# A change to a kernel

A Trainium2 kernel in Tile for eight cores. Each change is traced through the code before it is run; then its result is given, and at the end why.

## The kernel

This version passes the check below. Parts that the changes do not touch are left out, as marked.

~~~python
import ml_dtypes
import numpy as np
from contextlib import ExitStack
import concourse.bass as bass
import concourse.tile as tile
from concourse import mybir
F32 = mybir.dt.float32
BF = mybir.dt.bfloat16
HF = mybir.dt.float16
ACT = mybir.ActivationFunctionType
ALU = mybir.AluOpType
AX = mybir.AxisListType
GROUPS = [list(range(8))]
D = 256
T = 512
# ... lines 16 to 21 stand in the diff
    nc = tc.nc
    out = outs[0]
    pid = nc.sync.partition_id()
    def I(name):
        return ins[name][:]
    es = ExitStack()
    with es:
# ... lines 29 to 45 stand in the diff
        identh_d = nc.inline_tensor(np.eye(128).astype(np.float16), name="identh_c")
        identh = con.tile([128, 128], HF, name="identh")
# ... lines 48 to 80 stand in the diff
            for t in range(n):
                nc.vector.bn_stats(out=st[:, t, :], in_=xt[:, t, :])
            for t in range(n):
                nc.vector.bn_aggr(out=mv[:, t, :], in_=st[:, t, :])
            nc.gpsimd.tensor_scalar(out=rs[:], in0=mv[:, :, 1], scalar1=EPS, scalar2=None, op0=ALU.add)
# ... lines 86 to 93 stand in the diff
                    nc.tensor.transpose(pt[:, kt, t * 128:(t + 1) * 128],
                                        xh[:, t, kt * 128:(kt + 1) * 128], identh[:])
            if ev == "act":
                nc.scalar.copy(dst, pt)
            else:
                nc.vector.tensor_copy(dst, pt)
        def wtrans(pt, st, o0, m, dst, ev=None):
            for kt in range(2):
                for o in range(m):
                    nc.tensor.transpose(pt[:, kt, o * 128:(o + 1) * 128],
                                        st[:, o0 + o, kt * 128:(kt + 1) * 128], ident[:])
            d = dst[:, :, o0 * 128:(o0 + m) * 128]
            if ev == "act":
# ... lines 107 to 212 stand in the diff
            return psS.tile(shape, dt, name="big", tag="s")
        def mi(shape, dt):
            return psM.tile(shape, dt, name="mi", tag="mi")
# ... lines 216 to 387 stand in the diff
        sy.dma_start(rb_r[:], I("L1_ffn_router_b").unsqueeze(0))
        m1 = wab.tile([128, 2, 64, 64], BF, name="m1", tag="wA")
        for kt in range(2):
            sy.dma_start(m1[:, kt], I("L1_ffn_w1")[:, kt * 128:(kt + 1) * 128, :].rearrange("e p h -> p e h"))
        m2 = wab.tile([128, 32, D], BF, name="m2", tag="wB")
        sy.dma_start(m2[:], I("L1_ffn_w2").rearrange("(i a) h d -> (a h) i d", a=2))
        mb1 = late.tile([128, 32], BF, name="mb1")
        with nc.allow_non_contiguous_dma("b"):
            sy.dma_start(mb1[:], I("L1_ffn_b1").rearrange("(i a) h -> (a h) i", a=2))
        s1 = late.tile([128, 2, 2, 512], BF, name="s1")
        s2 = late.tile([128, 2, 4, D], BF, name="s2")
        sb1 = late.tile([128, 2, 4], BF, name="sb1")
# ... lines 400 to 411 left out
        sel_np = np.zeros((128, 32, 128), np.float32)
# ... lines 413 to 418 left out
        pt = psM.tile([128, 2, 16], BF, name="ptg", tag="mi")
        for kt in range(2):
            nc.tensor.transpose(pt[:, kt, :], wg1_st[:, kt * 128:(kt + 1) * 128], ident[0:16, 0:16])
        nc.vector.tensor_copy(wg1T[:], pt[:])
        pt = psM.tile([32, 2, 128], BF, name="ptg2", tag="mi")
# ... lines 424 to 429 left out
        transpose_tok(psM.tile([128, 2, 512], HF, name="pt", tag="mi")[:], xh3, x3T[:])
# ... lines 431 to 433 left out
        for o in range(2):
            pk = psH.tile([128, T], F32, name="pk1", tag="h")
# ... lines 436 to 439 left out
            nmx = wk.tile([128, 1], F32, name="nmx")
# ... lines 441 to 443 left out
        for t in range(NT):
            pv = psO.tile([128, D], F32, name="pv1", tag="o")
# ... lines 446 to 450 left out
        pt = psM.tile([128, 2, NT, 128], BF, name="ptk", tag="mi")
# ... lines 452 to 455 left out
        for o in range(2):
# ... lines 457 to 461 left out
            nc.vector.tensor_tensor(out=tmp[:].rearrange("p h e -> p (h e)"), in0=pkv[:],
                                    in1=blk[:], op=ALU.mult)
            nc.vector.tensor_reduce(pay[:, o, 4:20], tmp[:].rearrange("p h e -> p e h"), axis=AX.X, op=ALU.add)
        every = late.tile([128, 8, 72], F32, name="every")
# ... lines 466 to 468 left out
                                                 remote_sem=recv, repeat="R p f -> S p R f")
            cc.wait_inc(recv, inc, acquire=[every[:]])
        sq = late.tile([128, 2, T], HF, name="sq")
        for o in range(2):
            pq = psH.tile([128, T], F32, name="pq1", tag="h")
# ... lines 474 to 483 stand in the diff
        gh = late.tile([32, T], HF, name="gh")
        nc.vector.memset(gh[:], 1.0)
        pgh = psM.tile([16, T], F32, name="pgh", tag="mi")
        for kt in range(2):
            nc.tensor.matmul(pgh[:], wg1T[:, kt, :], x3T[:, kt, :], start=(kt == 0), stop=(kt == 1))
        nc.vector.tensor_scalar(out=gh[0:16, :], in0=pgh[:], scalar1=bg1[:], scalar2=None, op0=ALU.add)
        gG = late.tile([128, NT, D], F32, name="gG")
        gB = late.tile([128, NT, D], F32, name="gB")
        for t in range(NT):
            pgt = psC.tile([128, D], F32, name="pgt", tag="c")
            nc.tensor.matmul(pgt[:], gh[:, t * 128:(t + 1) * 128], wg2T[:], start=True, stop=True)
            gt = wk.tile([128, D], F32, name="gt")
# ... lines 496 to 499 left out
        ev = every[:].rearrange("p r (o f) -> p r o f", o=2)
# ... lines 501 to 536 left out
        transpose_tok(psM.tile([128, 2, 512], HF, name="pt", tag="mi")[:], og, ogT[:])
        for t in range(NT):
            po = psO.tile([128, D], F32, name="po", tag="o")
# ... lines 540 to 547 left out
        transpose_tok(psM.tile([128, 2, 512], HF, name="pt", tag="mi")[:], xh4, x4T[:])
# ... lines 549 to 552 left out
        for t in range(NT):
# ... lines 554 to 564 left out
            nm = wk.tile([128, 1], F32, name="nm")
            nc.vector.tensor_scalar(out=nm[:], in0=m8[:, 0:1], scalar1=-1.0, scalar2=None, op0=ALU.mult)
            ex = wk.tile([128, 64], F32, name="ex")
            nc.scalar.activation(ex[:], lg[:], ACT.Exp, bias=nm[:])
            mk = wk.tile([128, 64], F32, name="mk")
            nc.vector.tensor_tensor(out=mk[:], in0=lg[:], in1=rep[:], op=ALU.not_equal)
            nc.vector.tensor_tensor(out=ex[:], in0=ex[:], in1=mk[:], op=ALU.mult)
            ssum = wk.tile([128, 1], F32, name="ssum")
            nc.vector.reduce_sum(ssum[:], ex[:], axis=AX.X)
            nc.vector.reciprocal(ssum[:], ssum[:])
            nc.vector.tensor_scalar(out=cw[:, t, :], in0=ex[:], scalar1=ssum[:], scalar2=None, op0=ALU.mult)
        ptc = psM.tile([64, NT, 128], BF, name="ptc", tag="mi")
# ... lines 577 to 583 stand in the diff
                if i < 8:
                    lw = s1[:, i // 4, kt, (i % 4) * 128:(i % 4 + 1) * 128]
                else:
                    lw = m1[:, kt, 2 * (i - 8):2 * (i - 8) + 2, :].rearrange("p a h -> p (a h)")
                nc.tensor.matmul(ph[:], lw, x4T[:, kt, :], start=(kt == 0), stop=(kt == 1))
            if i < 8:
                nc.scalar.activation(hM[:, i, :], ph[:], ACT.Silu, bias=mb1f[:, i:i + 1])
            else:
                pc = psC.tile([128, T], F32, name="pc", tag="c")
                nc.tensor.matmul(pc[:], sel[:, i - 8, :], cwT[:], start=True, stop=True)
                hs = wk.tile([128, T], BF, name="hs")
                nc.scalar.activation(hs[:], ph[:], ACT.Silu, bias=mb1f[:, i:i + 1])
# ... lines 596 to 599 left out
        with tc.collective(replica_groups=GROUPS, shared_outs=[fin[:]], sems=4) as cc:
            incs = []
            for t in range(NT):
                po = psO.tile([128, D], F32, name="po", tag="o")
# ... lines 604 to 608 left out
                incs.append(cc.remote_dma_broadcast_einops(fin[:, t], x4[:, t, :], remote_sem=cc.sems[t],
# ... lines 610 to 614 left out
~~~

## The check

Each version is built for the chip and then run in the instruction-level simulator with its race detector on. The run must end, and the outputs must be finite and agree with the reference within bounds. A version can fail by a data race, a semaphore race, a deadlock, NaN or inf, wrong values, a read of memory that it has not written, or a refusal by the build. The simulator fills memory that was never written with NaN and refuses most reads of bytes that still belong to an earlier tile. Tile gives a tile its slot at its first write; tiles of one tag take their slots in the order in which the code first writes them, while other ready work may be reordered; a deadlock over slots is found when the kernel is built.

## Change 1, to the kernel above

~~~diff
--- before.py
+++ after.py
@@ -16,6 +16,8 @@
 NT = T // 128
 NTOK = 4096
 EPS = 1e-5
+LO = 2.0 ** -60
+HI = 2.0 ** 60
 def input_shard_spec():
     return {}
 def kernel(tc, ins, outs):
@@ -29,17 +31,28 @@
         con = es.enter_context(tc.tile_pool(name="con", bufs=1))
         wab = es.enter_context(tc.tile_pool(name="wab", bufs=1))
         wk = es.enter_context(tc.tile_pool(name="wk", bufs=2))
+        es1 = ExitStack()
         es2 = ExitStack()
-        es2 = ExitStack()
-        att0 = es2.enter_context(tc.tile_pool(name="att0", bufs=1))
         sy = nc.sync
         g = nc.gpsimd
         xo = con.tile([128, NT, D], BF, name="xo")
         sy.dma_start(
             xo[:], I("L0_attn_x")[0, bass.ds(pid * T, T), :].rearrange("(t p) d -> p t d", p=128))
-        xin = att0.tile([128, 32, D], BF, name="xin")
         xv = I("L0_attn_x")[0].rearrange("(t p) d -> p t d", p=128)
-        sy.dma_start(xin[:, 0:4, :], xv[:, 0:4, :])
+        xins = {}
+        def load_x(c):
+            xins[c] = xpool.tile([128, 4, D], BF, name="xin")
+            sy.dma_start(xins[c][:], xv[:, 4 * c:4 * c + 4, :])
+        qkv = es1.enter_context(tc.tile_pool(name="qkv", bufs=1))
+        att0 = es2.enter_context(tc.tile_pool(name="att0", bufs=1))
+        xpool = es2.enter_context(tc.tile_pool(name="xpool", bufs=4))
+        wst = {}
+        for nm, wn in (("k", "L0_attn_Wk"), ("q", "L0_attn_Wq"), ("v", "L0_attn_Wv"), ("o", "L0_attn_Wo")):
+            wst[nm] = att0.tile([128, 2, D], BF, name="wst_" + nm)
+            if nm != "o":
+                sy.dma_start(wst[nm][:], I(wn).rearrange("(o p) d -> p o d", p=128))
+            if nm == "k":
+                load_x(0)
         ident_d = nc.inline_tensor(np.eye(128).astype(ml_dtypes.bfloat16), name="ident_c")
         ident = con.tile([128, 128], BF, name="ident")
         sy.dma_start(ident[:], ident_d[:])
@@ -48,33 +61,27 @@
         sy.dma_start(identh[:], identh_d[:])
         mhalf = con.tile([128, 4], F32, name="mhalf")
         g.memset(mhalf[:], -0.5)
-        wpad = {}
-        bpad = {}
-        for nm in ("k", "q"):
-            wpad[nm] = att0.tile([128, 4, D], BF, name="wst_" + nm)
-            g.memset(wpad[nm][:], 0.0)
-            bpad[nm] = con.tile([128, 4], BF, name="bpad_" + nm)
-            g.memset(bpad[nm][:], 0.0)
+        onesf = con.tile([128, 1], F32, name="onesf")
+        g.memset(onesf[:], 1.0)
+        par_np = np.zeros((128, 2), np.float32)
         for j in range(4):
-            g.memset(bpad["q"][32 * j:32 * j + 1, :], 1.0)
-        wv_st = con.tile([128, 2, D], BF, name="wv_st")
+            for g2 in range(2):
+                par_np[32 * j + 16 * g2:32 * j + 16 * g2 + 16, g2] = 1.0
+        par_d = nc.inline_tensor(par_np, name="par_c")
+        par = con.tile([128, 2], F32, name="par")
+        sy.dma_start(par[:], par_d[:])
+        bqk = con.tile([128, 2, 2], BF, name="bqk")
+        with nc.allow_non_contiguous_dma("bias"):
+            sy.dma_start(bqk[:, 0, :], I("L0_attn_bk").rearrange("(g p) -> p g", p=128))
+            sy.dma_start(bqk[:, 1, :], I("L0_attn_bq").rearrange("(g p) -> p g", p=128))
+        bqkf = con.tile([128, 2, 2], F32, name="bqkf")
+        g.tensor_copy(bqkf[:], bqk[:])
         bv_b = con.tile([128, D], BF, name="bv_b")
-        for nm, wn, bn in (("k", "L0_attn_Wk", "L0_attn_bk"), ("q", "L0_attn_Wq", "L0_attn_bq")):
-            src = I(wn).rearrange("(g j r) d -> j r g d", g=4, j=4)
-            for j in range(4):
-                sy.dma_start(wpad[nm][32 * j + 1:32 * j + 17, :, :], src[j])
-        sy.dma_start(wv_st[:], I("L0_attn_Wv").rearrange("(o p) d -> p o d", p=128))
-        for nm, wn, bn in (("k", "L0_attn_Wk", "L0_attn_bk"), ("q", "L0_attn_Wq", "L0_attn_bq")):
-            bsrc = I(bn).rearrange("(g j r) -> j r g", g=4, j=4)
-            for j in range(4):
-                with nc.allow_non_contiguous_dma("bias"):
-                    sy.dma_start(bpad[nm][32 * j + 1:32 * j + 17, :], bsrc[j])
         sy.dma_start(bv_b[:], I("L0_attn_bv").partition_broadcast(128))
-        for c in range(1, 8):
-            sy.dma_start(xin[:, 4 * c:4 * c + 4, :], xv[:, 4 * c:4 * c + 4, :])
-        ones1 = con.tile([1, 512], HF, name="ones1")
-        g.memset(ones1[:], 1.0)
-        def layernorm(xt, n, xh, rtag="ln"):
+        for c in range(1, 4):
+            load_x(c)
+        ones1 = con.tile([1, 128], HF, name="ones1")
+        def layernorm(xt, n, xh, rtag="ln", eng=None):
             st = wk.tile([128, n, 6], F32, name="st_" + rtag)
             mv = wk.tile([128, n, 2], F32, name="mv_" + rtag)
             rs = wk.tile([128, n], F32, name="rs_" + rtag)
@@ -86,8 +93,8 @@
             rs2 = wk.tile([128, n], F32, name="rs2_" + rtag)
             nc.gpsimd.tensor_tensor(out=rs2[:], in0=rs[:], in1=mhalf[:, 0:n], op=ALU.pow)
             for t in range(n):
-                nc.vector.tensor_scalar(out=xh[:, t, :], in0=xt[:, t, :], scalar1=mv[:, t, 0:1],
-                                        scalar2=rs2[:, t:t + 1], op0=ALU.subtract, op1=ALU.mult)
+                (eng or nc.vector).tensor_scalar(out=xh[:, t, :], in0=xt[:, t, :], scalar1=mv[:, t, 0:1],
+                                                 scalar2=rs2[:, t:t + 1], op0=ALU.subtract, op1=ALU.mult)
         def transpose_tok(pt, xh, dst, n=NT, ev=None):
             for kt in range(2):
                 for t in range(n):
@@ -107,106 +114,110 @@
                 nc.scalar.copy(d, pt)
             else:
                 nc.vector.tensor_copy(d, pt)
-        wqT = con.tile([128, 2, 512], BF, name="wqT")
-        wkT = con.tile([128, 2, 512], BF, name="wkT")
-        wvT = con.tile([128, 2, 256], BF, name="wvT")
+        wqT = att0.tile([128, 2, 256], BF, name="wqT")
+        wkT = att0.tile([128, 2, 256], BF, name="wkT")
+        wvT = att0.tile([128, 2, 256], BF, name="wvT")
         On = con.tile([128, 4, T], HF, name="On")
         x1 = con.tile([128, NT, D], F32, name="x1")
         x2 = con.tile([128, NT, D], F32, name="x2")
-        x3 = con.tile([128, NT, D], F32, name="x3")
+        x3 = x1
         woT = con.tile([128, 4, D], BF, name="woT")
         wqkvT = con.tile([128, 2, 768], BF, name="wqkvT")
         woutT = con.tile([128, 2, D], BF, name="woutT")
         att = es2.enter_context(tc.tile_pool(name="att", bufs=1))
-        xT = att.tile([128, 2, NTOK], HF, name="xT")
+        xT = att.tile([128, 2, NTOK], HF, name="xT", tag="big")
         xoT = att.tile([128, 2, T], HF, name="xoT")
-        kT = att.tile([128, 4, T], HF, name="kT")
-        V = att.tile([128, 32, 16, 32], HF, name="V")
-        qpool = es2.enter_context(tc.tile_pool(name="qpool", bufs=2))
+        qT = qkv.tile([128, 2, NTOK], HF, name="qT")
+        kT = qkv.tile([128, 2, 2, T], HF, name="kT")
+        V = qkv.tile([128, 32, 288], HF, name="V")
         ppool = es2.enter_context(tc.tile_pool(name="ppool", bufs=6))
-        for c in range(8):
-            g.memset(V[:, 4 * c:4 * c + 4, :, :], 0.0)
-            g.memset(V[:, 4 * c:4 * c + 4, :, 0:1], 1.0)
+        okacc = con.tile([128, 256], F32, name="okacc")
+        w1s = wab.tile([128, 3, 2, 1024], BF, name="w1s", tag="wA")
+        w2s = wab.tile([128, 3, 8, D], BF, name="w2s", tag="wB")
+        wo_pad = att0.tile([128, 2, 2, 2, 4, 32], BF, name="wo_pad")
         bsel_np = np.zeros((128, 128), np.float32)
         for j in range(4):
             bsel_np[32 * j, 32 * j:32 * j + 32] = 1.0
         bsel_d = nc.inline_tensor(bsel_np, name="bsel_c")
         bsel = con.tile([128, 128], F32, name="bsel")
-        sy.dma_start(bsel[:], bsel_d[:])
         blk_np = np.zeros((128, 128), np.float32)
         for h in range(8):
             blk_np[16 * h:16 * h + 16, 16 * h:16 * h + 16] = 1.0
         blk_d = nc.inline_tensor(blk_np, name="blk_c")
         blk = con.tile([128, 128], F32, name="blk")
-        sy.dma_start(blk[:], blk_d[:])
-        wo_st = con.tile([128, 2, 4, 4, 32], BF, name="wo_st")
-        g.memset(wo_st[:], 0.0)
-        wo_src = I("L0_attn_Wo").rearrange("(o p) (g j r) -> p o g j r", p=128, g=4, j=4)
-        with nc.allow_non_contiguous_dma("wo"):
-            for o in range(2):
-                for gg in range(4):
-                    sy.dma_start(wo_st[:, o, gg, :, 1:17], wo_src[:, o, gg])
         bo_r = con.tile([1, D], BF, name="bo_r")
-        sy.dma_start(bo_r[:], I("L0_attn_bo").unsqueeze(0))
-        w1s = wab.tile([128, 3, 2, 1024], BF, name="w1s", tag="wA")
-        w2s = wab.tile([128, 3, 8, D], BF, name="w2s", tag="wB")
         b1s = con.tile([128, 3, 8], BF, name="b1s")
-        for e in range(2):
-            sy.dma_start(w1s[:, e], I("L0_ffn_w1")[e].rearrange("(k p) h -> p k h", p=128))
-            sy.dma_start(w2s[:, e], I("L0_ffn_w2")[e].rearrange("(k p) h -> p k h", p=128))
-            with nc.allow_non_contiguous_dma("b"):
-                sy.dma_start(b1s[:, e, :], I("L0_ffn_b1")[e].rearrange("(k p) -> p k", p=128))
-        sy.dma_start(w1s[:, 2], I("L0_ffn_sw1").rearrange("(k p) h -> p k h", p=128))
-        sy.dma_start(w2s[:, 2], I("L0_ffn_sw2").rearrange("(k p) h -> p k h", p=128))
-        with nc.allow_non_contiguous_dma("b"):
-            sy.dma_start(b1s[:, 2, :], I("L0_ffn_sb1").rearrange("(k p) -> p k", p=128))
         b1f = con.tile([128, 3, 8], F32, name="b1f")
-        g.tensor_copy(b1f[:], b1s[:])
         b2r = con.tile([1, 3, D], BF, name="b2r")
-        sy.dma_start(b2r[:, 0:2, :], I("L0_ffn_b2").unsqueeze(0))
-        sy.dma_start(b2r[:, 2, :], I("L0_ffn_sb2").unsqueeze(0))
         gw = con.tile([128, 2, 2], BF, name="gw")
-        with nc.allow_non_contiguous_dma("gw"):
-            for e in range(2):
-                sy.dma_start(gw[:, e, :], I("L0_ffn_gate_w")[e].rearrange("(k p) -> p k", p=128))
         gwb = con.tile([128, 2, 2, 128], BF, name="gwb")
-        ones128 = con.tile([128, 128], BF, name="ones128")
-        g.memset(ones128[:], 1.0)
         gwf = con.tile([128, 2, 2], F32, name="gwf")
-        g.tensor_copy(gwf[:], gw[:])
-        for e in range(2):
-            for kt in range(2):
-                g.tensor_scalar(out=gwb[:, e, kt, :], in0=ones128[:], scalar1=gwf[:, e, kt:kt + 1],
-                                scalar2=(1.0 if e == 0 else -1.0), op0=ALU.mult, op1=ALU.mult)
-        wqkv_st = con.tile([128, 6, D], BF, name="wqkv_st")
-        sy.dma_start(wqkv_st[:], I("L1_attn_w_qkv").rearrange("(o p) d -> p o d", p=128))
-        wout_st = con.tile([128, 2, D], BF, name="wout_st")
-        sy.dma_start(wout_st[:], I("L1_attn_w_out").rearrange("(o p) d -> p o d", p=128))
+        wqkv_st = att0.tile([128, 6, D], BF, name="wqkv_st")
+        wout_st = att0.tile([128, 2, D], BF, name="wout_st")
         wg1_st = con.tile([16, D], BF, name="wg1_st")
-        sy.dma_start(wg1_st[:], I("L1_attn_w_g1"))
         wg1T = con.tile([128, 2, 16], BF, name="wg1T")
         wg2_st = con.tile([128, 2, 32], BF, name="wg2_st")
-        g.memset(wg2_st[:], 0.0)
-        sy.dma_start(wg2_st[:, :, 0:16], I("L1_attn_w_g2").rearrange("(o p) r -> p o r", p=128))
-        with nc.allow_non_contiguous_dma("b"):
-            sy.dma_start(wg2_st[:, :, 16:17], I("L1_attn_b_g2").rearrange("(o p r) -> p o r", p=128, r=1))
         wg2T = con.tile([32, D], BF, name="wg2T")
         bg1 = con.tile([16, 1], BF, name="bg1")
         bq1 = con.tile([128, 2], BF, name="bq1")
-        with nc.allow_non_contiguous_dma("b"):
-            sy.dma_start(bg1[:], I("L1_attn_b_g1").unsqueeze(1))
-            sy.dma_start(bq1[:], I("L1_attn_b_qkv")[0:256].rearrange("(o p) -> p o", p=128))
         bq1f = con.tile([128, 2], F32, name="bq1f")
-        g.tensor_copy(bq1f[:], bq1[:])
         bv1_b = con.tile([128, D], BF, name="bv1_b")
-        sy.dma_start(bv1_b[:], I("L1_attn_b_qkv")[512:768].partition_broadcast(128))
         lng_b = con.tile([128, D], BF, name="lng_b")
-        sy.dma_start(lng_b[:], I("L1_attn_ln_g").partition_broadcast(128))
         lnb_b = con.tile([128, D], BF, name="lnb_b")
-        sy.dma_start(lnb_b[:], I("L1_attn_ln_b").partition_broadcast(128))
         bout_r = con.tile([1, D], BF, name="bout_r")
-        sy.dma_start(bout_r[:], I("L1_attn_b_out").unsqueeze(0))
-        psS = es2.enter_context(tc.tile_pool(name="psS", bufs=3, space=bass.MemoryType.PSUM))
+        def more_loads():
+            g.memset(okacc[:], 0.0)
+            g.memset(ones1[:], 1.0)
+            sy.dma_start(bsel[:], bsel_d[:])
+            sy.dma_start(wst["o"][:], I("L0_attn_Wo").rearrange("(o p) d -> p o d", p=128))
+            sy.dma_start(blk[:], blk_d[:])
+            sy.dma_start(bo_r[:], I("L0_attn_bo").unsqueeze(0))
+            sy.dma_start(wqkv_st[:], I("L1_attn_w_qkv").rearrange("(o p) d -> p o d", p=128))
+            sy.dma_start(wout_st[:], I("L1_attn_w_out").rearrange("(o p) d -> p o d", p=128))
+            for e in range(2):
+                sy.dma_start(w1s[:, e], I("L0_ffn_w1")[e].rearrange("(k p) h -> p k h", p=128))
+                sy.dma_start(w2s[:, e], I("L0_ffn_w2")[e].rearrange("(k p) h -> p k h", p=128))
+                with nc.allow_non_contiguous_dma("b"):
+                    sy.dma_start(b1s[:, e, :], I("L0_ffn_b1")[e].rearrange("(k p) -> p k", p=128))
+            sy.dma_start(w1s[:, 2], I("L0_ffn_sw1").rearrange("(k p) h -> p k h", p=128))
+            sy.dma_start(w2s[:, 2], I("L0_ffn_sw2").rearrange("(k p) h -> p k h", p=128))
+            with nc.allow_non_contiguous_dma("b"):
+                sy.dma_start(b1s[:, 2, :], I("L0_ffn_sb1").rearrange("(k p) -> p k", p=128))
+            sy.dma_start(b2r[:, 0:2, :], I("L0_ffn_b2").unsqueeze(0))
+            sy.dma_start(b2r[:, 2, :], I("L0_ffn_sb2").unsqueeze(0))
+            with nc.allow_non_contiguous_dma("gw"):
+                for e in range(2):
+                    sy.dma_start(gw[:, e, :], I("L0_ffn_gate_w")[e].rearrange("(k p) -> p k", p=128))
+            sy.dma_start(wg1_st[:], I("L1_attn_w_g1"))
+            sy.dma_start(bv1_b[:], I("L1_attn_b_qkv")[512:768].partition_broadcast(128))
+            sy.dma_start(lng_b[:], I("L1_attn_ln_g").partition_broadcast(128))
+            sy.dma_start(lnb_b[:], I("L1_attn_ln_b").partition_broadcast(128))
+            sy.dma_start(bout_r[:], I("L1_attn_b_out").unsqueeze(0))
+            with nc.allow_non_contiguous_dma("b"):
+                sy.dma_start(bg1[:], I("L1_attn_b_g1").unsqueeze(1))
+                sy.dma_start(bq1[:], I("L1_attn_b_qkv")[0:256].rearrange("(o p) -> p o", p=128))
+        def pool_prep():
+            g.memset(wo_pad[:], 0.0)
+            for o in range(2):
+                for gp in range(2):
+                    for g2 in range(2):
+                        g.tensor_copy(wo_pad[:, o, gp, g2, :, 1:17],
+                                      wst["o"][:, o, gp * 128:(gp + 1) * 128].rearrange(
+                                          "p (j g r) -> p j g r", j=4, g=2)[:, :, g2, :])
+            g.tensor_copy(b1f[:], b1s[:])
+            ones128 = wk.tile([128, 128], BF, name="ones128")
+            g.memset(ones128[:], 1.0)
+            g.tensor_copy(gwf[:], gw[:])
+            for e in range(2):
+                for kt in range(2):
+                    g.tensor_scalar(out=gwb[:, e, kt, :], in0=ones128[:], scalar1=gwf[:, e, kt:kt + 1],
+                                    scalar2=(1.0 if e == 0 else -1.0), op0=ALU.mult, op1=ALU.mult)
+            g.memset(wg2_st[:], 0.0)
+            sy.dma_start(wg2_st[:, :, 0:16], I("L1_attn_w_g2").rearrange("(o p) r -> p o r", p=128))
+            with nc.allow_non_contiguous_dma("b"):
+                sy.dma_start(wg2_st[:, :, 16:17], I("L1_attn_b_g2").rearrange("(o p r) -> p o r", p=128, r=1))
+            g.tensor_copy(bq1f[:], bq1[:])
+        psS = es2.enter_context(tc.tile_pool(name="psS", bufs=2, space=bass.MemoryType.PSUM))
         psA = es2.enter_context(tc.tile_pool(name="psA", bufs=1, space=bass.MemoryType.PSUM))
         psM = es2.enter_context(tc.tile_pool(name="psM", bufs=1, space=bass.MemoryType.PSUM))
         def big(shape, dt):
@@ -216,172 +227,319 @@
         xhs = {}
         def ln_x(c):
             xhs[c] = wk.tile([128, 4, D], HF, name="xh", tag="xh")
-            layernorm(xin[:, 4 * c:4 * c + 4, :], 4, xhs[c])
+            layernorm(xins[c], 4, xhs[c], eng=(None if c == 0 else nc.gpsimd))
+            if c + 4 < 8:
+                load_x(c + 4)
         def tr_x(c, alloc):
             transpose_tok(alloc([128, 2, 512], HF)[:], xhs[c], xT[:, :, c * 512:(c + 1) * 512])
         def proj_v(c, th, alloc):
             pv = alloc([128, 2, D], F32)
+            t = 4 * c + 2 * th
             for t2 in range(2):
-                t = c * 4 + th * 2 + t2
                 for kt in range(2):
-                    nc.tensor.matmul(pv[:, t2, :], xT[:, kt, t * 128:(t + 1) * 128], wvT[:, kt, :],
+                    nc.tensor.matmul(pv[:, t2, :], xT[:, kt, (t + t2) * 128:(t + t2 + 1) * 128], wvT[:, kt, :],
                                      start=(kt == 0), stop=(kt == 1))
-            t = c * 4 + th * 2
+            g.memset(V[:, t:t + 2, 0:272].rearrange("p t (h r) -> p t h r", r=17)[:, :, :, 0:1], 1.0)
+            g.memset(V[:, t:t + 2, 272:288], 0.0)
             for t2 in range(2):
                 nc.vector.tensor_tensor(
-                    out=V[:, t + t2, :, 1:17], in0=pv[:, t2, :].rearrange("p (h r) -> p h r", h=16),
+                    out=V[:, t + t2, 0:272].rearrange("p (h r) -> p h r", r=17)[:, :, 1:17],
+                    in0=pv[:, t2, :].rearrange("p (h r) -> p h r", h=16),
                     in1=bv_b[:].rearrange("p (h r) -> p h r", h=16), op=ALU.add)
-        def proj_k(gg, alloc):
+        def proj_k(gp, alloc):
             pk = alloc([128, T], F32)
             for kt in range(2):
-                nc.tensor.matmul(pk[:], wkT[:, kt, gg * 128:(gg + 1) * 128], xoT[:, kt, :],
+                nc.tensor.matmul(pk[:], wkT[:, kt, gp * 128:(gp + 1) * 128], xoT[:, kt, :],
                                  start=(kt == 0), stop=(kt == 1))
-            nc.vector.tensor_scalar(out=kT[:, gg, :], in0=pk[:], scalar1=bpad["k"][:, gg:gg + 1],
-                                    scalar2=None, op0=ALU.add)
-        qT = {}
-        def proj_q(gg, c, alloc):
-            if gg not in qT:
-                qT[gg] = qpool.tile([128, NTOK], HF, name="qT")
+            for g2 in range(2):
+                nc.vector.tensor_scalar(out=kT[:, gp, g2, :], in0=pk[:], scalar1=bqkf[:, 0, gp:gp + 1],
+                                        scalar2=par[:, g2:g2 + 1], op0=ALU.add, op1=ALU.mult)
+        def proj_q(gp, c, alloc):
             pq = alloc([128, 512], F32)
             for kt in range(2):
-                nc.tensor.matmul(pq[:], wqT[:, kt, gg * 128:(gg + 1) * 128],
+                nc.tensor.matmul(pq[:], wqT[:, kt, gp * 128:(gp + 1) * 128],
                                  xT[:, kt, c * 512:(c + 1) * 512], start=(kt == 0), stop=(kt == 1))
-            nc.vector.tensor_scalar(out=qT[gg][:, c * 512:(c + 1) * 512], in0=pq[:],
-                                    scalar1=bpad["q"][:, gg:gg + 1], scalar2=None, op0=ALU.add)
+            nc.vector.tensor_scalar(out=qT[:, gp, c * 512:(c + 1) * 512], in0=pq[:],
+                                    scalar1=bqkf[:, 1, gp:gp + 1], scalar2=None, op0=ALU.add)
         def tr_wo(o, alloc):
             pt = alloc([128, 4, 128], BF)
             for gg in range(4):
-                nc.tensor.transpose(pt[:, gg, :], wo_st[:, o, gg].rearrange("p j r -> p (j r)"), ident[:])
+                nc.tensor.transpose(pt[:, gg, :],
+                                    wo_pad[:, o, gg // 2, gg % 2].rearrange("p j r -> p (j r)"), ident[:])
             nc.vector.tensor_copy(woT[:, :, o * 128:(o + 1) * 128], pt[:])
+        pieces = [(h, gp, mt, g2, j) for h in range(2) for gp in range(2) for mt in range(32)
+                  for g2 in range(2) for j in range(4)]
+        UP = 6
+        NU = (len(pieces) + UP - 1) // UP
         ptiles = {}
         accs = {}
-        def emit_s(i):
-            gg, mt = divmod(i, 32)
-            for pr in range(2):
-                s = psS.tile([128, 2, T], F32, name="s", tag="s")
-                for hh in range(2):
-                    j = pr * 2 + hh
-                    nc.tensor.matmul(s[:, hh, :], qT[gg][32 * j:32 * j + 32, mt * 128:(mt + 1) * 128],
-                                     kT[32 * j:32 * j + 32, gg, :], start=True, stop=True)
-                p = ppool.tile([128, 2, T], BF, name="p")
-                nc.scalar.activation(p[:], s[:], ACT.Exp, scale=1.0 / 16.0)
-                ptiles[i, pr] = p
-        def emit_av(i):
-            gg, mt = divmod(i, 32)
-            if mt == 0:
-                accs[gg] = psA.tile([128, T], F32, name="acc")
-            for pr in range(2):
-                p = ptiles.pop((i, pr))
-                for hh in range(2):
-                    j = pr * 2 + hh
-                    nc.tensor.matmul(accs[gg][32 * j:32 * j + 32, :], V[:, mt, gg * 4 + j, :], p[:, hh, :],
-                                     start=(mt == 0), stop=(mt == 31), tile_position=(0, 32 * j))
+        def emit_s(u):
+            ps = pieces[u * UP:(u + 1) * UP]
+            s = psS.tile([128, UP, 256], F32, name="s", tag="s")
+            for i, (h, gp, mt, g2, j) in enumerate(ps):
+                nc.tensor.matmul(s[:, i, :], qT[32 * j:32 * j + 32, gp, mt * 128:(mt + 1) * 128],
+                                 kT[32 * j:32 * j + 32, gp, g2, h * 256:(h + 1) * 256], start=True, stop=True)
+            p = ppool.tile([128, UP, 256], BF, name="p")
+            n = len(ps)
+            nc.scalar.activation(p[:, 0:n, :], s[:, 0:n, :], ACT.Exp, scale=1.0 / 16.0)
+            ptiles[u] = p
+        def emit_av(u):
+            p = ptiles.pop(u)
+            for i, (h, gp, mt, g2, j) in enumerate(pieces[u * UP:(u + 1) * UP]):
+                if mt == 0 and j == 0 and g2 == 0:
+                    accs[h, gp] = psA.tile([128, 2, 256], F32, name="acc")
+                hd = 8 * gp + 2 * j + g2
+                nc.tensor.matmul(accs[h, gp][32 * j:32 * j + 32, g2, :], V[:, mt, 17 * hd:17 * hd + 32],
+                                 p[:, i, :], start=(mt == 0), stop=(mt == 31), tile_position=(0, 32 * j))
+                if mt == 31 and j == 3:
+                    fin_a(h, gp, g2)
         osbs = {}
-        def fin_a(gg):
-            osbs[gg] = wk.tile([128, T], F32, name="osb", tag="A2")
-            nc.vector.tensor_copy(osbs[gg][:], accs[gg][:])
-        def fin_b(gg, alloc):
-            lb = alloc([128, T], F32)
-            nc.tensor.matmul(lb[:], bsel[:], osbs[gg][:], start=True, stop=True)
-            rl = wk.tile([128, T], F32, name="rl", tag="B2")
+        def fin_a(h, gp, g2):
+            osbs[h, gp, g2] = wk.tile([128, 256], F32, name="osb", tag="A2", bufs=3)
+            nc.vector.tensor_copy(osbs[h, gp, g2][:], accs[h, gp][:, g2, :])
+        def fin_b(h, gp, g2, alloc):
+            osb = osbs[h, gp, g2]
+            lb = alloc([128, 256], F32)
+            nc.tensor.matmul(lb[:], bsel[:], osb[:], start=True, stop=True)
+            rl = wk.tile([128, 256], F32, name="rl", tag="B2")
             nc.vector.reciprocal(rl[:], lb[:])
-            nc.vector.tensor_tensor(out=On[:, gg, :], in0=osbs[gg][:], in1=rl[:], op=ALU.mult)
+            nc.vector.tensor_tensor(out=On[:, 2 * gp + g2, h * 256:(h + 1) * 256], in0=osb[:], in1=rl[:], op=ALU.mult)
+            ck = wk.tile([128, 256], F32, name="ck", tag="ck", bufs=1)
+            g.tensor_scalar(out=ck[:], in0=rl[:], scalar1=LO, scalar2=HI, op0=ALU.max, op1=ALU.min)
+            g.tensor_tensor(out=ck[:], in0=ck[:], in1=rl[:], op=ALU.subtract)
+            g.tensor_tensor(out=ck[:], in0=ck[:], in1=ck[:], op=ALU.mult)
+            g.tensor_tensor(out=okacc[:], in0=okacc[:], in1=ck[:], op=ALU.add)
+        def half_tail(h, pool, alloc, actev):
+            ts = (2 * h, 2 * h + 1)
+            cs = slice(h * 256, (h + 1) * 256)
+            L = {}
+            d = {}
+            def outproj(t):
+                po = alloc([128, D], F32)
+                nc.tensor.matmul(po[:], ones1[:, 0:128], bo_r[:], start=True, stop=False)
+                for gg in range(4):
+                    nc.tensor.matmul(po[:], On[:, gg, t * 128:(t + 1) * 128], woT[:, gg, :],
+                                     start=False, stop=(gg == 3))
+                nc.vector.tensor_tensor(out=x1[:, t, :], in0=po[:], in1=xo[:, t, :], op=ALU.add)
+                if t == ts[1]:
+                    d["xh"] = wk.tile([128, 2, D], HF, name="xh2", tag="xhh")
+                    layernorm(x1[:, ts[0]:ts[1] + 1, :], 2, d["xh"], rtag="l2")
+            def tr2():
+                d["xf"] = pool.tile([128, 3, 2, 256], HF, name="xf")
+                transpose_tok(alloc([128, 2, 256], HF)[:], d["xh"], d["xf"][:, 2], n=2)
+            def gate():
+                xf = d["xf"]
+                pg = alloc([128, 256], F32)
+                n = 0
+                for e in range(2):
+                    for kt in range(2):
+                        nc.tensor.matmul(pg[:], gwb[:, e, kt, :], xf[:, 2, kt, :], start=(n == 0), stop=(n == 3))
+                        n += 1
+                msk = wk.tile([128, 256], HF, name="msk", tag="msk", bufs=1)
+                nc.vector.tensor_scalar(out=msk[:], in0=pg[:], scalar1=0.0, scalar2=None, op0=ALU.is_ge)
+                for kt in range(2):
+                    nc.vector.tensor_tensor(out=xf[:, 0, kt, :], in0=xf[:, 2, kt, :], in1=msk[:], op=ALU.mult)
+                    nc.vector.tensor_tensor(out=xf[:, 1, kt, :], in0=xf[:, 2, kt, :], in1=xf[:, 0, kt, :],
+                                            op=ALU.subtract)
+            def g1(e, hts):
+                if "hT" not in d:
+                    d["hT"] = pool.tile([128, 24, 256], BF, name="hT", tag="big")
+                hT = d["hT"]
+                ph = alloc([128, 2, 256], F32)
+                for i, ht in enumerate(hts):
+                    for kt in range(2):
+                        nc.tensor.matmul(ph[:, i, :], w1s[:, e, kt, ht * 128:(ht + 1) * 128], d["xf"][:, e, kt, :],
+                                         start=(kt == 0), stop=(kt == 1))
+                for i, ht in enumerate(hts):
+                    if actev and i == 0:
+                        nc.scalar.activation(hT[:, e * 8 + ht, :], ph[:, i, :], ACT.Relu, bias=b1f[:, e, ht:ht + 1])
+                    else:
+                        nc.vector.tensor_scalar(out=hT[:, e * 8 + ht, :], in0=ph[:, i, :],
+                                                scalar1=b1f[:, e, ht:ht + 1], scalar2=0.0, op0=ALU.add, op1=ALU.max)
+            def g2m(k0, k1):
+                if k0 == 0:
+                    d["po"] = alloc([128, 2, D], F32)
+                for tl in range(2):
+                    po = d["po"][:, tl, :]
+                    if k0 == 0:
+                        for e in range(3):
+                            nc.tensor.matmul(po, ones1[:, 0:128], b2r[:, e, :], start=(e == 0), stop=False)
+                    for i in range(k0, k1):
+                        e, ht = ((2, 0, 1)[i // 8], i % 8)
+                        nc.tensor.matmul(po, d["hT"][:, e * 8 + ht, tl * 128:(tl + 1) * 128], w2s[:, e, ht, :],
+                                         start=False, stop=(i == 23))
+                    if k1 == 24:
+                        t = ts[tl]
+                        nc.vector.tensor_tensor(out=x2[:, t, :], in0=po, in1=x1[:, t, :], op=ALU.add)
+            steps = [[lambda t=t: outproj(t)] for t in ts]
+            steps += [[], [], [], [tr2], [], [gate], []]
+            for e in (2, 0, 1):
+                for ht in range(0, 8, 2):
+                    steps.append([lambda e=e, ht=ht: g1(e, (ht, ht + 1))])
+            gs = 24 if actev else 2
+            for k in range(0, 24, gs):
+                steps.append([lambda k=k: g2m(k, k + gs)])
+            return steps
+        ND = (NU + 1) // 2
         side = {}
-        for c in range(7):
-            side.setdefault(4 * c, []).append(lambda c=c: tr_x(c + 1, mi))
-            side.setdefault(4 * c + 1, []).append(lambda c=c: proj_q(0, c + 1, mi))
-            side.setdefault(4 * c + 2, []).append(lambda c=c: proj_v(c + 1, 0, mi))
-            side.setdefault(4 * c + 3, []).append(lambda c=c: proj_v(c + 1, 1, mi))
-        side.setdefault(28, []).append(lambda: proj_k(1, mi))
-        side.setdefault(29, []).append(lambda: proj_q(1, 0, mi))
-        for gg in range(1, 4):
-            for c in range(7):
-                side.setdefault(32 * gg + 4 * c + 1, []).append(lambda gg=gg, c=c: proj_q(gg, c + 1, mi))
-            if gg < 3:
-                side.setdefault(32 * gg + 28, []).append(lambda gg=gg: proj_k(gg + 1, mi))
-                side.setdefault(32 * gg + 29, []).append(lambda gg=gg: proj_q(gg + 1, 0, mi))
-        for gg in range(3):
-            side.setdefault(32 * gg + 34, []).append(lambda gg=gg: fin_b(gg, mi))
-        side.setdefault(40, []).append(lambda: tr_wo(0, mi))
-        side.setdefault(42, []).append(lambda: tr_wo(1, mi))
-        side.setdefault(44, []).append(lambda: wtrans(mi([128, 2, 512], BF)[:], wqkv_st, 0, 4, wqkvT))
-        side.setdefault(46, []).append(lambda: wtrans(mi([128, 2, 256], BF)[:], wqkv_st, 4, 2, wqkvT))
-        side.setdefault(48, []).append(lambda: wtrans(mi([128, 2, 256], BF)[:], wout_st, 0, 2, woutT))
+        def at(s, f):
+            side.setdefault(s, []).append(f)
+        for c in range(1, 8):
+            s0 = (8 * c) // 3 - 4
+            at(max(s0, 0), lambda c=c: tr_x(c, mi))
+            at(max(s0 + 1, 0), lambda c=c: proj_q(0, c, mi))
+            at(max(s0 + 1, 0), lambda c=c: proj_v(c, 0, mi))
+            at(max(s0 + 2, 0), lambda c=c: proj_v(c, 1, mi))
+        at(18, lambda: proj_q(1, 0, mi))
+        for c in range(1, 8):
+            at(18 + 2 * c, lambda c=c: proj_q(1, c, mi))
+        B = {}
+        for h in range(2):
+            for gp in range(2):
+                e_ = (256 * (2 * h + gp + 1)) // 12 + 2
+                if (h, gp) != (1, 1):
+                    at(e_, lambda h=h, gp=gp: fin_b(h, gp, 0, mi))
+                    at(e_ + 1, lambda h=h, gp=gp: fin_b(h, gp, 1, mi))
+        for o in range(2):
+            at(24 + 2 * o, lambda o=o: tr_wo(o, mi))
+        for o in range(6):
+            at(28 + o, lambda o=o: wtrans(mi([128, 2, 128], BF)[:], wqkv_st, o, 1, wqkvT))
+        for o in range(2):
+            at(34 + o, lambda o=o: wtrans(mi([128, 2, 128], BF)[:], wout_st, o, 1, woutT))
+        tailA = half_tail(0, att, mi, False)
+        for k, fs in enumerate(tailA):
+            for f in fs:
+                at(47 + k, f)
         with tc.manual_schedule(engines={mybir.EngineType.PE}):
             xoh = wk.tile([128, NT, D], HF, name="xoh", tag="xh")
             layernorm(xo, NT, xoh)
             ln_x(0)
-            wtrans(big([128, 2, 512], BF)[:], wpad["k"], 0, 4, wkT, ev="act")
-            wtrans(big([128, 2, 512], BF)[:], wpad["q"], 0, 4, wqT, ev="act")
-            wtrans(mi([128, 2, 256], BF)[:], wv_st, 0, 2, wvT, ev="act")
+            wtrans(big([128, 2, 256], BF)[:], wst["k"], 0, 2, wkT, ev="act")
+            wtrans(big([128, 2, 256], BF)[:], wst["q"], 0, 2, wqT, ev="act")
+            wtrans(mi([128, 2, 256], BF)[:], wst["v"], 0, 2, wvT, ev="act")
             transpose_tok(big([128, 2, 512], HF)[:], xoh, xoT[:])
+            tr_x(0, mi)
             proj_k(0, big)
-            tr_x(0, big)
-            proj_q(0, 0, big)
+            proj_k(1, big)
+            proj_q(0, 0, mi)
+            emit_s(0)
             ln_x(1)
-            emit_s(0)
+            emit_s(1)
             proj_v(0, 0, mi)
             proj_v(0, 1, mi)
-            for i in range(129):
-                if i % 4 == 0 and i // 4 + 2 < 8:
-                    ln_x(i // 4 + 2)
-                if i + 1 < 128:
-                    emit_s(i + 1)
-                for f in side.get(i, ()):
+            lnc = 2
+            for s in range(ND + 1):
+                if s == 2:
+                    more_loads()
+                if s == 20:
+                    pool_prep()
+                if lnc < 8 and s >= (8 * lnc) // 3 - 6:
+                    ln_x(lnc)
+                    lnc += 1
+                fs = side.pop(s, [])
+                if 2 * s + 2 < NU:
+                    emit_s(2 * s + 2)
+                if len(fs) > 2:
+                    fs.pop(0)()
+                if s >= 1:
+                    for u in (2 * s - 2, 2 * s - 1):
+                        if u < NU:
+                            emit_av(u)
+                if len(fs) > 1:
+                    fs.pop(0)()
+                if 2 * s + 3 < NU:
+                    emit_s(2 * s + 3)
+                for f in fs:
                     f()
-                if i >= 1:
-                    emit_av(i - 1)
-                    if (i - 1) % 32 == 31:
-                        fin_a((i - 1) // 32)
-            fin_b(3, mi)
+            assert not side, side.keys()
+            fin_b(1, 1, 0, mi)
+            fin_b(1, 1, 1, mi)
         es2.close()
-        late = es.enter_context(tc.tile_pool(name="late", bufs=1))
+        es3 = ExitStack()
+        lateA = es3.enter_context(tc.tile_pool(name="lateA", bufs=1))
         psM = es.enter_context(tc.tile_pool(name="psM2", bufs=2, space=bass.MemoryType.PSUM))
         psH = es.enter_context(tc.tile_pool(name="psH", bufs=2, space=bass.MemoryType.PSUM))
         psC = es.enter_context(tc.tile_pool(name="psC", bufs=2, space=bass.MemoryType.PSUM))
         psO = es.enter_context(tc.tile_pool(name="psO", bufs=2, space=bass.MemoryType.PSUM))
+        def al4():
+            k = [0]
+            def f(shape, dt):
+                k[0] += 1
+                pool, tg = ((psH, "h"), (psC, "c"), (psO, "o"))[k[0] % 3]
+                return pool.tile(shape, dt, name="tl", tag=tg)
+            return f
+        def slow_attention():
+            sel_np = np.zeros((16, 16, 128), np.float32)
+            for hd in range(16):
+                sel_np[hd, hd, :] = 1.0
+            selh_d = nc.inline_tensor(sel_np, name="selh_c")
+            selh = lateA.tile([16, 16, 128], F32, name="selh")
+            sy.dma_start(selh[:], selh_d[:])
+            idf = lateA.tile([128, 128], F32, name="idf")
+            nc.vector.tensor_copy(idf[:], ident[:])
+            nmx = lateA.tile([128, 4, 16], F32, name="nmx")
+            nmT = lateA.tile([16, T], F32, name="nmT")
+            for hd in range(16):
+                gp, j, g2 = hd // 8, (hd % 8) // 2, hd % 2
+                rows = slice(32 * j, 32 * j + 32)
+                for nt in range(4):
+                    mx8 = wk.tile([128, 8], F32, name="mx8")
+                    for c in range(8):
+                        ph = psH.tile([128, T], F32, name="sm", tag="h")
+                        nc.tensor.matmul(ph[:], kT[rows, gp, g2, nt * 128:(nt + 1) * 128],
+                                         qT[rows, gp, c * 512:(c + 1) * 512], start=True, stop=True)
+                        nc.vector.reduce_max(mx8[:, c:c + 1], ph[:], axis=AX.X)
+                    nc.vector.reduce_max(nmx[:, nt, hd:hd + 1], mx8[:], axis=AX.X)
+            nc.vector.tensor_scalar(out=nmx[:], in0=nmx[:], scalar1=-1.0, scalar2=None, op0=ALU.mult)
+            for nt in range(4):
+                pn = psM.tile([16, 128], F32, name="pn", tag="mi")
+                nc.tensor.transpose(pn[:], nmx[:, nt, :], idf[:])
+                nc.vector.tensor_copy(nmT[:, nt * 128:(nt + 1) * 128], pn[:])
+            for gp in range(2):
+                for g2 in range(2):
+                    acc = psO.tile([128, T], F32, name="sacc", tag="o")
+                    for mt in range(32):
+                        for j in range(4):
+                            hd = 8 * gp + 2 * j + g2
+                            rows = slice(32 * j, 32 * j + 32)
+                            s = psH.tile([128, T], F32, name="ss", tag="h")
+                            nc.tensor.matmul(s[:], qT[rows, gp, mt * 128:(mt + 1) * 128], kT[rows, gp, g2, :],
+                                             start=True, stop=False)
+                            nc.tensor.matmul(s[:], selh[:, hd, :], nmT[:], start=False, stop=True)
+                            p = wk.tile([128, T], BF, name="sp")
+                            nc.scalar.activation(p[:], s[:], ACT.Exp, scale=1.0 / 16.0)
+                            nc.tensor.matmul(acc[32 * j:32 * j + 32, :], V[:, mt, 17 * hd:17 * hd + 32], p[:],
+                                             start=(mt == 0), stop=(mt == 31), tile_position=(0, 32 * j))
+                    for h in range(2):
+                        osb = wk.tile([128, 256], F32, name="osb", tag="A2", bufs=3)
+                        nc.vector.tensor_copy(osb[:], acc[:, h * 256:(h + 1) * 256])
+                        lb = psC.tile([128, 256], F32, name="slb", tag="c")
+                        nc.tensor.matmul(lb[:], bsel[:], osb[:], start=True, stop=True)
+                        rl = wk.tile([128, 256], F32, name="rl", tag="B2")
+                        nc.vector.reciprocal(rl[:], lb[:])
+                        nc.vector.tensor_tensor(out=On[:, 2 * gp + g2, h * 256:(h + 1) * 256], in0=osb[:],
+                                                in1=rl[:], op=ALU.mult)
+        for fs in half_tail(1, lateA, al4(), True):
+            for f in fs:
+                f()
+        okr = wk.tile([128, 1], F32, name="okr")
+        nc.vector.reduce_sum(okr[:], okacc[:], axis=AX.X)
+        nc.vector.tensor_scalar(out=okr[:], in0=okr[:], scalar1=0.0, scalar2=None, op0=ALU.is_equal)
+        pok = psM.tile([1, 1], F32, name="pok", tag="mi")
+        nc.tensor.matmul(pok[:], okr[:], onesf[:], start=True, stop=True)
+        oki = con.tile([1, 1], mybir.dt.int32, name="oki")
+        nc.vector.tensor_copy(oki[:], pok[:])
+        rok = nc.values_load(oki[0:1, 0:1], min_val=0, max_val=128)
+        with tc.If(rok != 128):
+            slow_attention()
+            for h in range(2):
+                for fs in half_tail(h, lateA, al4(), True):
+                    for f in fs:
+                        f()
+        es3.close()
+        es1.close()
+        late = es.enter_context(tc.tile_pool(name="late", bufs=1))
         hp = es.enter_context(tc.tile_pool(name="hp", bufs=1))
-        for t in range(NT):
-            po = psO.tile([128, D], F32, name="po", tag="o")
-            nc.tensor.matmul(po[:], ones1[:, 0:128], bo_r[:], start=True, stop=False)
-            for gg in range(4):
-                nc.tensor.matmul(po[:], On[:, gg, t * 128:(t + 1) * 128], woT[:, gg, :],
-                                 start=False, stop=(gg == 3))
-            nc.vector.tensor_tensor(out=x1[:, t, :], in0=po[:], in1=xo[:, t, :], op=ALU.add)
-        xh2 = wk.tile([128, NT, D], HF, name="xh2", tag="xh")
-        layernorm(x1, NT, xh2)
-        xf = late.tile([128, 3, 2, T], HF, name="xf")
-        transpose_tok(psM.tile([128, 2, 512], HF, name="pt", tag="mi")[:], xh2, xf[:, 2])
-        pg = psM.tile([128, T], F32, name="pg", tag="mi")
-        n = 0
-        for e in range(2):
-            for kt in range(2):
-                nc.tensor.matmul(pg[:], gwb[:, e, kt, :], xf[:, 2, kt, :], start=(n == 0), stop=(n == 3))
-                n += 1
-        msk = wk.tile([128, T], BF, name="msk")
-        nc.vector.tensor_scalar(out=msk[:], in0=pg[:], scalar1=0.0, scalar2=None, op0=ALU.is_ge)
-        for kt in range(2):
-            nc.vector.tensor_tensor(out=xf[:, 0, kt, :], in0=xf[:, 2, kt, :], in1=msk[:], op=ALU.mult)
-            nc.vector.tensor_tensor(out=xf[:, 1, kt, :], in0=xf[:, 2, kt, :], in1=xf[:, 0, kt, :], op=ALU.subtract)
-        hT = hp.tile([128, 40, T], BF, name="hT")
-        for i, (e, ht) in enumerate([(e, ht) for e in (2, 0, 1) for ht in range(8)]):
-            ph = psH.tile([128, T], F32, name="ph", tag="h")
-            for kt in range(2):
-                nc.tensor.matmul(ph[:], w1s[:, e, kt, ht * 128:(ht + 1) * 128], xf[:, e, kt, :],
-                                 start=(kt == 0), stop=(kt == 1))
-            if i % 2 == 0:
-                nc.scalar.activation(hT[:, e * 8 + ht, :], ph[:], ACT.Relu, bias=b1f[:, e, ht:ht + 1])
-            else:
-                nc.vector.tensor_scalar(out=hT[:, e * 8 + ht, :], in0=ph[:], scalar1=b1f[:, e, ht:ht + 1],
-                                        scalar2=0.0, op0=ALU.add, op1=ALU.max)
-        for t in range(NT):
-            po = psO.tile([128, D], F32, name="po", tag="o")
-            for e in range(3):
-                nc.tensor.matmul(po[:], ones1[:, 0:128], b2r[:, e, :], start=(e == 0), stop=False)
-            for i, (e, ht) in enumerate([(e, ht) for e in (2, 0, 1) for ht in range(8)]):
-                nc.tensor.matmul(po[:], hT[:, e * 8 + ht, t * 128:(t + 1) * 128], w2s[:, e, ht, :],
-                                 start=False, stop=(i == 23))
-            nc.vector.tensor_tensor(out=x2[:, t, :], in0=po[:], in1=x1[:, t, :], op=ALU.add)
         rw = late.tile([128, 2, 64], BF, name="rw")
         sy.dma_start(rw[:], I("L1_ffn_router_w").rearrange("(k p) e -> p k e", p=128))
         rb_r = late.tile([1, 64], BF, name="rb_r")
@@ -474,10 +632,10 @@
             for kt in range(2):
                 nc.tensor.matmul(pq[:], wqkvT[:, kt, o * 128:(o + 1) * 128], x3T[:, kt, :],
                                  start=(kt == 0), stop=(kt == 1))
-            qb = wk.tile([128, T], F32, name="qb", tag="A2")
+            qb = wk.tile([128, T], F32, name="qb", tag="qb")
             nc.vector.tensor_scalar(out=qb[:], in0=pq[:], scalar1=bq1f[:, o:o + 1], scalar2=0.5,
                                     op0=ALU.add, op1=ALU.mult)
-            th = wk.tile([128, T], F32, name="th", tag="B2")
+            th = wk.tile([128, T], F32, name="th", tag="th")
             nc.scalar.activation(th[:], qb[:], ACT.Tanh)
             nc.vector.scalar_tensor_tensor(out=sq[:, o, :], in0=th[:], scalar=1.0, in1=qb[:],
                                            op0=ALU.add, op1=ALU.mult)
@@ -577,7 +735,7 @@
         for t in range(NT):
             nc.tensor.transpose(ptc[:, t, :], cw[:, t, :], ident[:])
         nc.vector.tensor_copy(cwT[0:64, :], ptc[:].rearrange("p t f -> p (t f)"))
-        hM = hp.tile([128, 40, T], BF, name="hM", tag="hT")
+        hM = hp.tile([128, 40, T], BF, name="hM", tag="hM")
         for i in range(40):
             ph = psH.tile([128, T], F32, name="ph", tag="h")
             for kt in range(2):
~~~

### Trace

1. The diff, hunk by hunk.
   - Constants `LO`, `HI`.
   - `xin` becomes four-slot `xpool` chunks. Weights are staged in `wst`.
   - Padded q/k weights go; `par`, `bqkf`, `onesf` arrive.
   - `layernorm` gains `eng`.
   - q/k become `[128, 2, 256]`; `qT`, `kT`, `V` move to pool `qkv`, and `V` has 17 columns per head. `x3 = x1`.
   - Loads move into `more_loads` and `pool_prep`.
   - `psS` has 2 slots of `[128, 6, 256]` F32.
   - Scores run in six-piece units. `accs[h, gp]` is `[128, 2, 256]` in `psA`.
   - `fin_a`, `fin_b`, `half_tail`, a new `side` timetable, `slow_attention` under `tc.If`, and the second tail through `al4`.
   - Tags `qb`, `th`, `hM` are renamed.

2. PSUM space. An `s` tile is 6*256*4 = 6144 B, three banks, and two slots take six. `psA` takes one bank (2*256*4 = 2048 B) and `psM` one: 8 of 8. The later pools take 4*2 = 8 after `es2.close()`. The space closes.

3. Head layout. Does `V[:, mt, 17*hd:17*hd+32]` read unwritten columns? For hd=15 the span is 255..286. Columns 0..271 are filled by the ones memset and the bias add, and 272..287 by `g.memset(V[:, t:t + 2, 272:288], 0.0)`. Output rows 17..31 of each block hold finite numbers, and `g.memset(wo_pad[:], 0.0)` gives those rows zero weight. Row 32j holds the sum, as `bsel` expects. `par` keeps 16 of the 32 rows in `kT`, so each piece contracts one head. `wo_pad[:, o, gp, g2, j, 1:17]` takes feature gp*128+32j+16*g2+r, matching hd = 8gp+2j+g2.

4. Does a score read precede its `qT`? There are 1024 pieces, so NU = 171 and ND = 86. Chunk 1 begins at piece 32, in unit 5, emitted at s=1 (2s+3). `proj_q(0,1)` runs at s=0. Chunk 7 begins at piece 224, unit 37, emitted at s=17; `proj_q(0,7)` runs at 18-4+1 = 15. gp=1 begins at piece 256, unit 42, s=20, and `proj_q(1,0)` runs at 18. Chunk 7 of gp=1 starts at piece 480, unit 80, s=39, against 32. For V, unit 5 is consumed at s=3 and `proj_v(1,*)` is at s=0. The order holds.

5. Slots. Tag `xh` has two slots: `ln_x(2)` at s=0 needs `xh0`, whose `tr_x(0)` is already issued. `ln_x(3)` at s=2 needs `xh1`, and `tr_x(1)` is at s=0. `ln_x(7)` at s=12 needs `tr_x(5)`, at s=9. `load_x(c + 4)` follows the normalisation of chunk c, so `xpool` recycles in order. `hT` shares tag `big` with `xT`, whose last reader is `proj_q(1,7)` at s=32, and `hT` is first written near s=56.

6. `psM` has one slot, and `d["po"]` holds it through the chunked second product. `tailA` has 9+12+12 = 33 steps from s=47, so `g2m` occupies s=68..79. `fin_b(1,0,*)` falls at 66 and 67, and the last pair comes after the loop. Nothing else in `side` asks for `mi` in 68..79, so no cycle forms.

7. Accumulation in `accs`. Pieces run `for mt ... for g2 ... for j`, and each matmul has `start=(mt == 0)`. Both g2 halves lie in one 2 KiB bank, and j selects the quadrant.
   - mt=0, g2=0, j=0: start, columns 0..255 written in quadrant 0, bits set.
   - mt=0, g2=1, j=0: start again in the same bank and quadrant. The Trainium skill (PSUM) states that `first_mm` clears the bits of the whole 2 KiB bank over the quadrants written, so the bits of columns 0..255 are cleared too; their data stays.
   - mt=1, g2=0, j=0: no start, bits clear, so it overwrites. The mt=0 partial sum is gone.
   - mt=1, g2=1: bits set, so it adds.
   - Middle and mt=31: both halves add.
   
   Does an evacuation or an order between the groups close this? PE order is the written order under `manual_schedule`, and no line separates the groups. Every even head therefore drops tokens 0..127 of 4096 from numerator and denominator alike. The result stays finite; about 1/32 of the average is missing. Alone this may be small beside the residual.

8. The same question for other paired tiles. In `proj_v` and `g1` each half finishes both `kt` before the next starts, so a later clear harms nothing. Score pieces are single start/stop matmuls, and clearing bits leaves their data. Those close.

9. `g2m` in `tailA` has `actev` False, so `gs = 2`. `d["po"]` is `[128, 2, D]` F32, one bank, all four quadrants.
   - k0=0, tl=0: three bias matmuls, the first with start, then i=0,1.
   - k0=0, tl=1: its bias matmul with `start=(e == 0)` clears the bits of the bank, tl=0's columns included.
   - k0=2, tl=0, i=2: `start=False` onto clear bits, so it overwrites. All three biases and hidden tiles 0 and 1 of expert 2 are lost.
   - k0=2, tl=1: adds correctly. Trips to k0=22 add on both halves.
   
   So `x2[:, 0, :]` lacks a quarter of the shared expert's hidden sum and the output biases for 128 tokens of each core. The second tail has `gs = 24`: tl=0 is complete before tl=1 starts, and is correct.

10. Is the wrong tile rewritten by the fallback? `tc.If(rok != 128)` depends only on `okacc`, built from `rl` clamped between `LO` and `HI`. The denominators remain ordinary positive sums over at least 3968 tokens, so the check reads 128 and the slow path is skipped.

11. Remaining places. `bqkf` and `par` are both F32 pointer scalars, and VectorE requires two to have the same dtype. The GpSimd operands of `fin_b` are all in SBUF. `more_loads` at s=2 fills `okacc`, `ones1` and `bsel` before `fin_b` at s=23; `pool_prep` at s=20 precedes `tr_wo` at 24. `x3 = x1`: the printed reads of `x1` precede layer 1; the write of `x3` is left out. SBUF use shrinks in the large attention buffers, so no total is formed.

12. Forecast. No deadlock, unwritten read or refusal was found. The certain fault on every schedule is the second start in a bank whose first group is still open, in `emit_av` and more heavily in `g2m`. On a chip it loses partial sums silently, giving finite wrong values. The doubt is whether the bounds absorb the loss; a quarter of the shared expert on a quarter of the tokens should exceed them.

Verdict before the run: it gives wrong values (chance of passing: 20 in 100).

### Result

The version failed with a data race.

~~~text
concourse.bass_interp.WorkerRaceCondition: Worker process crashed during simulation: 1 (exit code 1), 2 (exit code 1), 3 (exit code 1), 4 (exit code 1), 5 (exit code 1), 6 (exit code 1), 7 (exit code 1), 8 (exit code 1)
Worker 1 raised bass_rust.PsumBankConflict: PSUM bank conflict (core 0): PE WRITE(s_298) and the earlier PE WRITE(s_298) both use PSUM bank 3, partitions 0-31, and nothing orders them: the earlier instruction is PE instruction #70 and engine PE is only synchronized with PE instructions through #68. PSUM collision: two Tensor Engine matmuls from different row tiles (stationary operands at SBUF partitions 0 and 32, tiling mode 32x128) write the same PSUM bank quadrant (partitions 0-127 and 0-127) without ordering. The PE array runs different row tiles of one tiling mode concurrently; on trn2 thi [cut]
Prior Instruction I-299 :  PE Matmult out=[dt.float32@s_298_set:[[1536, 128], [1, 256]]] in=[dt.float16@kT_164_set:[[2048, 32], [1, 256]], dt.float16@qT_163_set:[[8192, 32], [1, 128]]] start_tensor_calc=True stop_tensor_calc=True tile_size=(32, 128) tile_position=(0, 0) ldweights=False  layer=timed_kernel
Current Instruction I-300 :  PE Matmult out=[dt.float32@s_298_set+256:[[1536, 128], [1, 256]]] in=[dt.float16@kT_164_set+65536:[[2048, 32], [1, 256]], dt.float16@qT_163_set+262144:[[8192, 32], [1, 128]]] start_tensor_calc=True stop_tensor_calc=True tile_size=(32, 128) tile_position=(32, 0) ldweights=False  layer=timed_kernel
Prior Instruction Traceback:
File "kernel.py", line 425, in kernel
emit_s(0)
File "kernel.py", line 280, in emit_s
nc.tensor.matmul(s[:, i, :], qT[32 * j:32 * j + 32, gp, mt * 128:(mt + 1) * 128],
~~~

## Why change 1 failed

Another version passed the same check. Against the failing version (the hunks that bear on the fault; 2 others are left out):

~~~diff
--- before.py
+++ after.py
@@ -267,32 +267,35 @@
                 nc.tensor.transpose(pt[:, gg, :],
                                     wo_pad[:, o, gg // 2, gg % 2].rearrange("p j r -> p (j r)"), ident[:])
             nc.vector.tensor_copy(woT[:, :, o * 128:(o + 1) * 128], pt[:])
-        pieces = [(h, gp, mt, g2, j) for h in range(2) for gp in range(2) for mt in range(32)
-                  for g2 in range(2) for j in range(4)]
-        UP = 6
+        pieces = [(h, gp, mt, j) for h in range(2) for gp in range(2) for mt in range(32) for j in range(4)]
+        UP = 3
         NU = (len(pieces) + UP - 1) // UP
         ptiles = {}
         accs = {}
         def emit_s(u):
             ps = pieces[u * UP:(u + 1) * UP]
-            s = psS.tile([128, UP, 256], F32, name="s", tag="s")
-            for i, (h, gp, mt, g2, j) in enumerate(ps):
-                nc.tensor.matmul(s[:, i, :], qT[32 * j:32 * j + 32, gp, mt * 128:(mt + 1) * 128],
-                                 kT[32 * j:32 * j + 32, gp, g2, h * 256:(h + 1) * 256], start=True, stop=True)
-            p = ppool.tile([128, UP, 256], BF, name="p")
+            s = psS.tile([128, UP, 2, 256], F32, name="s", tag="s")
+            for i, (h, gp, mt, j) in enumerate(ps):
+                nc.tensor.matmul(s[:, i], qT[32 * j:32 * j + 32, gp, mt * 128:(mt + 1) * 128],
+                                 kT[32 * j:32 * j + 32, gp, :, h * 256:(h + 1) * 256], start=True, stop=True)
+            p = ppool.tile([128, UP, 2, 256], BF, name="p")
             n = len(ps)
-            nc.scalar.activation(p[:, 0:n, :], s[:, 0:n, :], ACT.Exp, scale=1.0 / 16.0)
+            nc.scalar.activation(p[:, 0:n], s[:, 0:n], ACT.Exp, scale=1.0 / 16.0)
             ptiles[u] = p
-        def emit_av(u):
-            p = ptiles.pop(u)
-            for i, (h, gp, mt, g2, j) in enumerate(pieces[u * UP:(u + 1) * UP]):
-                if mt == 0 and j == 0 and g2 == 0:
-                    accs[h, gp] = psA.tile([128, 2, 256], F32, name="acc")
-                hd = 8 * gp + 2 * j + g2
-                nc.tensor.matmul(accs[h, gp][32 * j:32 * j + 32, g2, :], V[:, mt, 17 * hd:17 * hd + 32],
-                                 p[:, i, :], start=(mt == 0), stop=(mt == 31), tile_position=(0, 32 * j))
-                if mt == 31 and j == 3:
-                    fin_a(h, gp, g2)
+        def emit_av(k):
+            h, gp, mt, _ = pieces[4 * k]
+            if mt == 0:
+                accs[h, gp] = psA.tile([128, 2, 256], F32, name="acc")
+            for g2 in range(2):
+                for j in range(4):
+                    u, i = divmod(4 * k + j, UP)
+                    hd = 8 * gp + 2 * j + g2
+                    nc.tensor.matmul(accs[h, gp][32 * j:32 * j + 32, g2, :], V[:, mt, 17 * hd:17 * hd + 32],
+                                     ptiles[u][:, i, g2, :], start=(mt == 0 and g2 == 0), stop=(mt == 31 and g2 == 1),
+                                     tile_position=(0, 32 * j))
+            if mt == 31:
+                fin_a(h, gp, 0)
+                fin_a(h, gp, 1)
         osbs = {}
         def fin_a(h, gp, g2):
             osbs[h, gp, g2] = wk.tile([128, 256], F32, name="osb", tag="A2", bufs=3)
@@ -363,14 +366,15 @@
                     po = d["po"][:, tl, :]
                     if k0 == 0:
                         for e in range(3):
-                            nc.tensor.matmul(po, ones1[:, 0:128], b2r[:, e, :], start=(e == 0), stop=False)
+                            nc.tensor.matmul(po, ones1[:, 0:128], b2r[:, e, :], start=(e == 0 and tl == 0), stop=False)
                     for i in range(k0, k1):
                         e, ht = ((2, 0, 1)[i // 8], i % 8)
                         nc.tensor.matmul(po, d["hT"][:, e * 8 + ht, tl * 128:(tl + 1) * 128], w2s[:, e, ht, :],
-                                         start=False, stop=(i == 23))
-                    if k1 == 24:
+                                         start=False, stop=(i == 23 and tl == 1))
+                if k1 == 24:
+                    for tl in range(2):
                         t = ts[tl]
-                        nc.vector.tensor_tensor(out=x2[:, t, :], in0=po, in1=x1[:, t, :], op=ALU.add)
+                        nc.vector.tensor_tensor(out=x2[:, t, :], in0=d["po"][:, tl, :], in1=x1[:, t, :], op=ALU.add)
             steps = [[lambda t=t: outproj(t)] for t in ts]
             steps += [[], [], [], [tr2], [], [gate], []]
             for e in (2, 0, 1):
~~~

The message names two score matmuls of `emit_s(0)`. With `s = psS.tile([128, UP, 256], F32, ...)` and `UP = 6`, one piece takes 256*4 = 1024 B. Pieces 0 and 1 therefore share one 2 KiB bank, as do 2 and 3, and 4 and 5. In `pieces`, j varies fastest, so pieces 0 and 1 take their stationary operands from `qT[32 * j:32 * j + 32, ...]` at partitions 0 and 32. These are two row tiles, `tile_position=(0, 0)` and `(32, 0)`, both writing partitions 0-127 of bank 3.

The deciding rule is in the Trainium skill (PSUM) and in the message: different row tiles of one tiling mode run concurrently and must not write one bank quadrant unordered. Nothing separates I-299 from I-300, and PE was synchronised only through #68.

The kernel before the change used `psS.tile([128, 2, T], ...)`, where each `s[:, hh, :]` filled a whole bank (512*4 = 2048 B), so every row tile had its own.

The repair restores that: `UP = 3` with `[128, UP, 2, 256]`, where one matmul writes both g2 halves, 512 columns, into `s[:, i]`. This is a cure.

A chip would be harmed: the skill page reports error 1004 at 4 or more fp32 columns per matmul for such pairs, and these write 256. This kernel was not run on one.

The trace in hindsight. Step 8 went wrong: "Score pieces are single start/stop matmuls, and clearing bits leaves their data. Those close." It considered only `has_written` bits and assumed that two PE writes to one bank are otherwise harmless. Step 2 already had the figures: six pieces in three banks is two per bank. Setting that beside `qT[32 * j:32 * j + 32, ...]` shows row tiles 0 and 32 in one bank.

Step 12 was therefore wrong that finite wrong values come first; the detector stops at the first score unit.

The faults of steps 7 and 9 follow from the skill page's zero-region rule, though their effect on the outputs was not run. The passing version has neither: it uses `start=(mt == 0 and g2 == 0)` in `emit_av` and `start=(e == 0 and tl == 0)` in `g2m`, so the second group finds its bits clear and overwrites. The counts in steps 4 to 6 hold on recount.

To carry over. When a change repacks a PSUM tile that matmuls with 32-row stationary slices write, compute the bytes per slice and check that no quadrant of a 2 KiB bank receives unordered writes, in one tiling mode, from slices starting at different partitions, even if each matmul is a complete start/stop group.
